# A change to a kernel

A Trainium2 kernel in Tile for eight cores. Each change is traced through the code before it is run; then its result is given, and at the end why.

## The inputs

From the reference program:

~~~python
kernel_name = 'mk_metaformer_d1_conv_nhwc768_r2_e43b19'
~~~

The reference program's inputs, by name, type and shape, before any split over the cores:

~~~text
x: bfloat16 [4, 32, 32, 384]
L0_conv_in_proj_w: bfloat16 [384, 384]
L0_conv_conv_w: bfloat16 [192, 1, 3, 3]
L0_conv_conv_b: bfloat16 [192]
L0_conv_x_proj_w: bfloat16 [4, 56, 192]
L0_conv_dt_projs_w: bfloat16 [4, 192, 24]
L0_conv_dt_projs_b: bfloat16 [4, 192]
L0_conv_A_logs: bfloat16 [768, 16]
L0_conv_Ds: bfloat16 [768]
L0_conv_out_norm_g: bfloat16 [192]
L0_conv_out_norm_b: bfloat16 [192]
L0_conv_out_proj_w: bfloat16 [384, 192]
L0_ffn_Wg: bfloat16 [8, 384]
L0_ffn_bg: bfloat16 [8]
L0_ffn_W1: bfloat16 [8, 469, 384]
L0_ffn_W2: bfloat16 [8, 469, 384]
L0_ffn_W3: bfloat16 [8, 384, 469]
~~~

## The kernel

This version passes the check below. Parts that the changes do not touch are left out, as marked.

~~~python
import numpy as np
import concourse.bass as bass
import concourse.tile as tile
from concourse import mybir
from concourse.libnrt import PhysicalAddress
from concourse.replica_groups import get_dma_mask_from_physical, get_hbm_peer, logical_to_physical_core_id
BF = mybir.dt.bfloat16
F32 = mybir.dt.float32
I32 = mybir.dt.int32
A = mybir.AluOpType
AF = mybir.ActivationFunctionType
AX = mybir.AxisListType
DS = bass.ds
GROUPS = [list(range(8))]
D = 384
DI = 192
N = 16
R = 24
L = 1024
F = 469
E = 8
NBLK = 15
NP = 8
BS = 64
NT = 8
PB = ("core_a", "core_b")
ALL = ("core_a", "core_b", "hbm")
def input_shard_spec():
    return {
        "x": (PB, None, None, None),
        "L0_conv_x_proj_w": ("hbm", None, None),
        "L0_conv_dt_projs_w": ("hbm", None, None),
        "L0_conv_dt_projs_b": ("hbm", None),
        "L0_conv_A_logs": ("hbm", None),
        "L0_conv_Ds": ("hbm",),
        "L0_ffn_W1": (ALL, None, None),
        "L0_ffn_W2": (ALL, None, None),
        "L0_ffn_W3": (ALL, None, None),
    }
def _consts(nc):
# ... lines 41 to 45 left out
    i64 = np.tile(np.eye(64, dtype=np.float32), (2, 2))
    io = np.tile(np.arange(128, dtype=np.float32)[None, :], (128, 1))
# ... lines 48 to 50 left out
    bst = np.tile(blks, (128, 1))
    erow = np.tile((8.0 - np.arange(8, dtype=np.float32))[None, :], (128, 1))
    thr = np.tile((BS * np.arange(NT, dtype=np.float32))[None, :], (128, 1))
# ... lines 54 to 56 left out
def _rank_addr(arm, r):
    base = arm.logical - arm.logical % 8
    return PhysicalAddress.from_phys(logical_to_physical_core_id(base + r, arm.node_id_4, trn_type="TRN2"))
def kernel(tc, ins, outs):
    nc = tc.nc
    V, G, S, T, SY = nc.vector, nc.gpsimd, nc.scalar, nc.tensor, nc.sync
    ins = {k: v[tuple(slice(None) for _ in v.shape)] for k, v in ins.items()}
    out = outs[0][:, :, :, :]
    xin = ins["x"].rearrange("b h w d -> (b h w) d")
    pid = nc.partition_id()
    par = pid % 2
    cblk, cmisc = _consts(nc)
    def psview(t, n):
        return t[:].rearrange("p (a b) -> p a b", b=n)
    def gsplit(t):
        return t[:].rearrange("p (q c) -> p c q", c=8)
    import contextlib
    st = contextlib.ExitStack()
    with st:
        P = st.enter_context(tc.sbuf_pool(name="keep", bufs=1))
        PS = st.enter_context(tc.psum_pool(name="ps", bufs=2))
        DR = st.enter_context(tc.tile_pool(name="dr", bufs=1, space=bass.MemoryType.DRAM))
        mid = contextlib.ExitStack()
        M = mid.enter_context(tc.sbuf_pool(name="mid", bufs=1))
        pro = contextlib.ExitStack()
        Q = pro.enter_context(tc.sbuf_pool(name="pro", bufs=1))
        man = contextlib.ExitStack()
        man.enter_context(tc.manual_schedule())
        x_sb = P.tile([128, 8, D], BF, name="x_sb")
        cb = P.tile([128, 640], BF, name="cb")
        wip = Q.tile([128, 3, D], BF, name="wip")
        cwn = Q.tile([128, 2, 9], BF, name="cwn")
        cbias = P.tile([128, 2], BF, name="cbias")
        wx = Q.tile([56, 2, DI], BF, name="wx")
        wdt = Q.tile([128, 2, 2, R], BF, name="wdt")
        alog = P.tile([128, 3, N], BF, name="alog")
        dsb = P.tile([128, 3, 1], BF, name="dsb")
        dtb = P.tile([128, 3, 1], BF, name="dtb")
        msc = P.tile([128, NP + NBLK + 8 + NT], F32, name="msc")
        gbc = P.tile([128, DI], BF, name="gbc")
        bbc = P.tile([128, DI], BF, name="bbc")
        bgb = P.tile([1, E], BF, name="bgb")
        wgn = P.tile([8, D], BF, name="wgn")
        won = P.tile([128, 3, DI], BF, name="won")
        def load_t(q, dst, src2d):
            v = src2d.rearrange("(k d) n -> d k n", k=2)
            q.dma_start(dst[:, 0:2, :], v[0:128])
            q.dma_start(dst[0:64, 2, :], v[128:192, 0])
            q.dma_start(dst[64:128, 2, :], v[128:192, 1])
        S.dma_start(cb[:], cblk[:, :])
        load_t(G, alog, ins["L0_conv_A_logs"])
        G.dma_start(wip[:], ins["L0_conv_in_proj_w"].rearrange("(a p) d -> p a d", p=128))
        for c in range(8):
            (S if c % 2 else SY).dma_start(x_sb[:, c, :], xin[DS((par * (7 - 2 * c) + c) * 128, 128), :])
        scr = P.tile([128, 1], F32, name="scr")
        eps6 = P.tile([128, 1], F32, name="eps6")
        eps5 = P.tile([128, 1], F32, name="eps5")
        wz = Q.tile([128, 512], BF, name="wz")
        V.memset(eps5[:], 1e-5)
        V.memset(eps6[:], 1e-6)
        V.memset(wz[:], 0.0)
        def preload(fn):
            S.activation(scr[:], eps5[:], fn)
        preload(AF.Exp)
        cw_in = ins["L0_conv_conv_w"].rearrange("d a h w -> d (a h w)")
        cbv = ins["L0_conv_conv_b"].unsqueeze(1)
        G.dma_start(cwn[:, 0, :], cw_in[0:128, :])
# ... lines 124 to 140 left out
        ident, tri, i2 = cb[:, 0:128], cb[:, 256:384], cb[:, 384:512]
        i64, iota = cb[:, 384:448], cb[:, 512:640]
        perm = P.tile([128, 128], BF, name="perm")
        ones = P.tile([128, 128], BF, name="ones")
        onesf = P.tile([128, 128], F32, name="onesf")
        G.memset(ones[:], 1.0)
        G.memset(onesf[:], 1.0)
        WP = 4608
        wall = P.tile([128, E, WP], BF, name="wall")
        wallf = wall[:].rearrange("p e f -> p (e f)")
        xs = [P.tile([128, L], BF, name=f"xs{i}") for i in range(3)]
        dt01 = M.tile([128, 2, L], F32, name="dt01", tag="dt01")
        dt2 = M.tile([128, L], F32, name="dt2")
        dt = [dt01[:, 0, :], dt01[:, 1, :], dt2[:]]
        dtuT = M.tile([128, 3, 8, 128], BF, name="dtuT")
        dgs = [[M.tile([128, 8, 64], BF, name=f"dg{k}_{n}") for n in range(N)] for k in range(2)]
        am = M.tile([128, 3, N], F32, name="am")
        sz = M.tile([128, 4, DI], BF, name="sz")
        wn = M.tile([128, 4, D], BF, name="wn")
        bT = M.tile([128, 2, 8, N], F32, name="bT")
        bTb = M.tile([128, 2, 8, N], BF, name="bTb")
        dsd = M.tile([128, 3, 128], BF, name="dsd")
        gz = P.tile([128, 4, DI], BF, name="gz")
        bz = P.tile([128, 4, DI], BF, name="bz")
        woT0 = P.tile([128, D], BF, name="woT0")
        woT1 = P.tile([64, D], BF, name="woT1")
        wgT = P.tile([128, 3, E], BF, name="wgT")
        yk0 = P.tile([128, 512], BF, name="yk0")
        ys0 = P.tile([128, 512], BF, name="ys0")
        yk1 = P.tile([128, 512], BF, name="yk1")
        ys1 = P.tile([128, 512], BF, name="ys1")
        yr0 = P.tile([128, 512], BF, name="yr0")
        yr1 = P.tile([128, 512], BF, name="yr1")
        cdr = DR.tile([2, N, L], BF, name="cdr")
        LA = 10
        def build_dg(k, n, eng):
            d = dgs[k][n]
            if eng is S:
                for c in range(8):
                    S.mul(d[:, c, :], i64, bT[:, k, c, n:n + 1])
            else:
                eng.tensor_mul(d[:], i64.unsqueeze(1).to_broadcast([128, 8, 64]),
                               bTb[:, k, :, n].unsqueeze(2).to_broadcast([128, 8, 64]))
        dtus = {}
        def mul_dtu(t, eng):
            dtus[t] = M.tile([128, L], BF, name="dtu", tag="dtu")
            eng.tensor_mul(dtus[t][:], dt[t], xs[t][:])
        def trans_dtu(t, cp):
            for g in range(2):
                pt = PS.tile([128, 512], BF, name="ptu", tag="m")
                for c in range(4):
                    T.transpose(pt[:, c * 128:(c + 1) * 128], gsplit(dtus[t])[:, 4 * g + c], ident)
                cp(dtuT[:, t, 4 * g:4 * g + 4, :].rearrange("p c d -> p (c d)"), pt[:])
        with pro:
            W = pro.enter_context(tc.sbuf_pool(name="prow", bufs=2))
            ea = W.tile([128, 3, N], F32, name="ea")
            G.tensor_scalar(ea[:], alog[:], 80.0, None, A.min)
            S.activation(ea[:], ea[:], AF.Exp)
            preload(AF.Sqrt)
            G.tensor_scalar(am[:], ea[:], -1.0, None, A.mult)
            pwz = PS.tile([128, 512], F32, name="pwz", tag="m")
            for i in range(10):
                T.matmul(pwz[:], wz[:, 0:128], wz[:], start=True, stop=True)
            xhp = [Q.tile([128, 34, 34], BF, name="xhp0"), Q.tile([128, 34, 34], BF, name="xhp1")]
            G.memset(xhp[0][:], 0.0)
            G.memset(xhp[1][:], 0.0)
            wxT0 = Q.tile([128, 2, 64], BF, name="wxT0")
            wxT1 = Q.tile([128, 2, 64], BF, name="wxT1")
            G.memset(wxT0[:], 0.0)
            G.memset(wxT1[:], 0.0)
            G.memset(wn[64:128, 3, :], 0.0)
            wiT = Q.tile([128, 3, D], BF, name="wiT")
            wiD = Q.tile([128, 3, 128], BF, name="wiD")
            def wi_prep():
                for kt in range(3):
                    pt = PS.tile([128, 3, 128], BF, name="pt", tag="b")
                    for a in range(3):
                        T.transpose(pt[:, a, :], wip[:, a, kt * 128:(kt + 1) * 128], ident)
                    S.copy(wiT[:, kt, :], pt[:].rearrange("p a b -> p (a b)"))
                    G.tensor_copy(wiD[:, kt, :].rearrange("p (a b) -> p a b", a=2),
                                  wiT[:, kt, 128:192].unsqueeze(1).to_broadcast([128, 2, 64]))
            st6 = Q.tile([128, 8, 6], F32, name="st6")
            mv = Q.tile([128, 8, 2], F32, name="mv")
            rs = Q.tile([128, 8], F32, name="rs")
            xn = Q.tile([128, 8, D], BF, name="xn")
            xnT = Q.tile([128, 3, L], BF, name="xnT")
            cwr = Q.tile([128, 2, 2, 9], BF, name="cwr")
            cws = Q.tile([128, 2, 9], BF, name="cws")
            cds = Q.tile([128, 2, 9, 128], BF, name="cds")
            for t in range(2):
                G.tensor_copy(cwr[:, 0, t, :], cwn[:, t, :])
                G.tensor_copy(cwr[:, 1, t, :], cwn[:, t, ::-1])
            G.tensor_copy(cws[:].rearrange("p a b -> p (a b)"),
                          cwr[:, DS(par, 1), :, :].rearrange("p o a b -> p (o a b)"))
            for t, pat in ((0, ident), (1, i2)):
                G.tensor_mul(cds[:, t], pat.unsqueeze(1).to_broadcast([128, 9, 128]),
                             cws[:, t, :].unsqueeze(2).to_broadcast([128, 9, 128]))
            def norm(q):
                V.reciprocal(rs[:, 2 * q:2 * q + 2], rs[:, 2 * q:2 * q + 2])
                for c in (2 * q, 2 * q + 1):
                    V.tensor_scalar(xn[:, c, :], x_sb[:, c, :], mv[:, c, 0:1], rs[:, c:c + 1],
                                    A.subtract, A.mult)
            def warm(n):
                for _ in range(n):
                    T.matmul(pwz[:, 0:128], wz[:, 0:128], wz[:, 0:128], start=True, stop=True)
            def stat(q):
                qs = slice(2 * q, 2 * q + 2)
                for c in (2 * q, 2 * q + 1):
                    V.bn_stats(st6[:, c, :], x_sb[:, c, :])
                for c in (2 * q, 2 * q + 1):
                    V.bn_aggr(mv[:, c, :], st6[:, c, :])
                S.activation(rs[:, qs], mv[:, qs, 1], AF.Sqrt, bias=eps6[:])
            def xtr(c):
                pt = PS.tile([128, 3, 128], F32, name="ptx", tag="m")
                for kt in range(3):
                    T.matmul(pt[:, kt, :], xn[:, c, kt * 128:(kt + 1) * 128], perm[:], start=True, stop=True)
                (S.copy if c < 5 or c == 6 else V.tensor_copy)(xnT[:, :, c * 128:(c + 1) * 128], pt[:])
            def inproj(m, hf):
                hs = slice(hf * 512, (hf + 1) * 512)
                for kt in range(3):
                    T.matmul(pxh[m][:, hs], wiT[:, kt, 0:128] if m == 0 else wiD[:, kt, :],
                             xnT[:, kt, hs], start=kt == 0, stop=kt == 2)
                (S.copy if m else V.tensor_copy)(
                    xhp[m][:, 1 + 16 * hf:17 + 16 * hf, 1:33],
                    pxh[m][:, hs].rearrange("p (h w) -> p h w", w=32))
            stat(0)
            warm(20)
            wi_prep()
            stat(1)
            V.tensor_copy(perm[:], cb[:, 0:256].rearrange("p (a b) -> p a b", a=2)[:, DS(par, 1), :].rearrange("p a b -> p (a b)"))
            stat(2)
            norm(0)
            warm(8)
            pwd = PS.tile([128, L], BF, name="pwd", tag="b")
            pw, pd = pwd[:, 0:512], pwd[:, 512:1024]
# ... lines 276 to 279 left out
            wdtT = Q.tile([R, 2, DI], BF, name="wdtT")
            for k in range(2):
                T.transpose(pd[0:R, k * DI:k * DI + 128], wdt[:, k, 0, :], ident)
                T.transpose(pd[0:R, k * DI + 128:k * DI + DI], wdt[0:64, k, 1, :], ident[0:64, 0:64])
            warm(6)
            xtr(0)
            xtr(1)
            warm(8)
            stat(3)
            norm(1)
            preload(AF.Silu)
            xtr(2)
            xtr(3)
            warm(8)
            norm(2)
            norm(3)
            xtr(4)
            xtr(5)
            for (d0, d1, s0) in ((0, 24, 0), (32, 48, 40), (48, 64, 24)):
                n = d1 - d0
                V.tensor_copy(wxT0[:, :, d0:d1],
                              pw[:, 0:128].rearrange("p (k c) -> p k c", k=2)[:, :, s0:s0 + n])
                for k in range(2):
                    r = slice(64 * k, 64 * k + 64)
                    V.tensor_copy(wxT1[r, k, d0:d1], pw[r, 128 + k * 64 + s0:128 + k * 64 + s0 + n])
            V.tensor_copy(wdtT[:].rearrange("p a b -> p (a b)"), pd[0:R, 0:2 * DI])
            pxh = {1: PS.tile([128, L], F32, name="pxh1", tag="b")}
            inproj(1, 0)
            xtr(6)
            xtr(7)
            pxh[0] = PS.tile([128, L], F32, name="pxh0", tag="b")
            inproj(1, 1)
            inproj(0, 0)
            inproj(0, 1)
            pc2 = PS.tile([128, L], F32, name="pc2", tag="acc", bufs=1)
            for tp in range(9):
                kh, kw = tp // 3, tp % 3
                for hf in range(2):
                    gr = slice(64 * hf, 64 * hf + 64)
                    T.matmul(pc2[:, hf * 512:(hf + 1) * 512], cds[gr, 1, tp, :],
                             xhp[1][gr, kh + 16 * hf:kh + 16 * hf + 16, kw:kw + 32],
                             start=tp == 0, stop=tp == 8)
            pc = PS.tile([128, L], F32, name="pc", tag="b")
            for hf in range(2):
                for tp in range(9):
                    kh, kw = tp // 3, tp % 3
                    T.matmul(pc[:, hf * 512:(hf + 1) * 512], cds[:, 0, tp, :],
                             xhp[0][:, kh + 16 * hf:kh + 16 * hf + 16, kw:kw + 32],
                             start=tp == 0, stop=tp == 8)
            pz = PS.tile([128, L], F32, name="pz", tag="acc", bufs=1)
            pzv = psview(pz, 256)
            for c in range(4):
                for kt in range(3):
                    T.matmul(pzv[:, c, 0:DI], xnT[:, kt, c * 128:(c + 1) * 128], wiT[:, kt, DI:2 * DI],
                             start=kt == 0, stop=kt == 2)
            S.activation(xs[2][0:64, :], pc2[0:64, :], AF.Silu, bias=cbias[0:64, 1:2])
            S.activation(xs[2][64:128, :].rearrange("p (w h) -> p h w", w=32),
                         pc2[64:128, :].rearrange("p (h w) -> p h w", w=32),
                         AF.Silu, bias=cbias[64:128, 1:2])
            for hf in range(2):
                hs = slice(hf * 512, (hf + 1) * 512)
                S.activation(xs[0][:, hs], pc[:, hs], AF.Silu, bias=cbias[:, 0:1])
                V.tensor_copy(xs[1][:].rearrange("p (w h) -> p w h", w=32)[:, :, 16 * hf:16 * hf + 16],
                              xs[0][:, hs].rearrange("p (h w) -> p w h", w=32))
            S.activation(sz[:], pzv[:, :, 0:DI], AF.Silu)
            preload(AF.Softplus)
            dc = [Q.tile([48, L], BF, name=f"dc{k}") for k in range(2)]
            pdc = {}
            def xproj(k):
                pb = PS.tile([48, L], F32, name="pdc", tag="b")
                kr = slice(64 * k, 64 * k + 64)
                for hf in range(2):
                    hs = slice(hf * 512, (hf + 1) * 512)
                    T.matmul(pb[:, hs], wxT0[:, k, 0:48], xs[k][:, hs], start=True, stop=False)
                    T.matmul(pb[:, hs], wxT1[kr, k, 0:48], xs[2][kr, hs], start=False, stop=True)
                pdc[k] = pb
            def dc_copy(k, cp):
                for hf in range(2):
                    hs = slice(hf * 512, (hf + 1) * 512)
                    cp(dc[k][:, hs], pdc[k][:, hs])
                SY.dma_start(cdr[k, :, :], dc[k][32:48, :])
            def bproj(k):
                pB = PS.tile([128, 512], F32, name="pB", tag="m")
                pBv = pB[:, 0:128].rearrange("p (c n) -> p c n", c=8)
                pB2 = PS.tile([128, 512], F32, name="pB2", tag="m")
                pB2v = pB2[:, 0:128].rearrange("p (c n) -> p c n", c=8)
                kr = slice(64 * k, 64 * k + 64)
                for c in range(8):
                    T.matmul(pBv[:, c, :], gsplit(xs[k])[:, c], wxT0[:, k, 48:64], start=True, stop=True)
                for c in range(8):
                    T.matmul(pB2v[:, c, :], gsplit(xs[2])[kr, c], wxT1[kr, k, 48:64], start=True, stop=True)
                bt1 = W.tile([128, 128], F32, name="bt1")
                V.tensor_copy(bt1[:], pB[:, 0:128])
                V.tensor_add(bT[:, k].rearrange("p c n -> p (c n)"), bt1[:], pB2[:, 0:128])
                G.tensor_copy(bTb[:, k], bT[:, k])
            def dtproj(t):
                pb = PS.tile([128, L], F32, name="pdt", tag="b")
                for hf in range(2):
                    hs = slice(hf * 512, (hf + 1) * 512)
                    if t < 2:
                        T.matmul(pb[:, hs], wdtT[:, t, 0:128], dc[t][0:R, hs], start=True, stop=True)
                    else:
                        T.matmul(pb[0:64, hs], wdtT[:, 0, 128:192], dc[0][0:R, hs], start=True, stop=True)
                        T.matmul(pb[64:128, hs], wdtT[:, 1, 128:192], dc[1][0:R, hs], start=True, stop=True)
                S.activation(dt[t], pb[:], AF.Softplus, bias=dtb[:, t, :])
# ... lines 385 to 388 left out
            dc_copy(1, S.copy)
            bproj(0)
            mul_dtu(0, V)
            build_dg(0, 0, V)
            build_dg(0, 1, V)
# ... lines 394 to 401 left out
        with scn:
            W = scn.enter_context(tc.sbuf_pool(name="scw", bufs=3, reuse_waits="tile"))
            accs = {}
            def add(t, src, lhs, first, last):
                acc = accs[t // 2]
                for hf in range(2):
                    hs = slice(hf * 512, (hf + 1) * 512)
                    if t != 1:
                        T.matmul(acc[:, hs], lhs, src[:, hs], start=first, stop=last)
                    else:
                        tr = src[:].rearrange("p (w h) -> p h w", w=32)[:, 16 * hf:16 * hf + 16, :]
                        T.matmul(acc[:, hs].rearrange("p (h w) -> p h w", w=32), lhs, tr, start=False, stop=last)
            NQ = 4
            cbts, das, pbs, hcs = {}, {}, {}, {}
            def stage_a(u):
                t, n = divmod(u, N)
                if n % NQ == 0:
                    cbt = W.tile([128, NQ, L], BF, name="cbt", tag="cbt", bufs=2)
# ... lines 420 to 425 left out
                da = W.tile([128, L], F32, name="da", bufs=3)
                das[u] = da
                S.activation(da[:], dt[t], AF.Exp, scale=am[:, t, n:n + 1])
            def stage_b(u):
                t, n = divmod(u, N)
                pb = PS.tile([128, L], F32, name="pbb", tag="b")
# ... lines 432 to 443 left out
            def stage_c(u):
                t, n = divmod(u, N)
                h = W.tile([128, L], BF, name="h", bufs=3)
                V.tensor_tensor_scan(h[:], das[u][:], pbs[u][:], 0.0, A.mult, A.add)
                hc = W.tile([128, L], BF, name="hc", bufs=4)
                hcs[u] = hc
                dve = n in (4, 9, 14) if t < 2 else n == 15
                (V if dve else G).tensor_mul(hc[:], h[:], cbts[u // NQ][:, n % NQ, :])
            def stage_d(u):
                t, n = divmod(u, N)
                if n == 0 and t != 1:
                    accs[t // 2] = PS.tile([128, L], F32, name="acc", tag="acc", bufs=1)
                if n == 0:
                    add(t, xs[t], dsd[:, t, :], t != 1, False)
                add(t, hcs[u], ident, False, n == N - 1 and t > 0)
                if t == 1 and n == N - 1:
                    acc = accs[0]
                    S.copy(yk0[:], acc[:, 0:512])
                    S.copy(ys0[:], acc[:, 512:1024][:, ::-1])
            def prep12(i, key):
                w_ = wn
                SY.dma_start(w_[:, 0:3, :], ins[key][0, 0:384, :].rearrange("(a p) d -> p a d", p=128))
                SY.dma_start(w_[0:85, 3, :], ins[key][0, 384:469, :])
                return w_
            def prep12t(w_, i, kt):
                pt = PS.tile([128, 512], BF, name="ptw", tag="m")
                for a in range(4):
                    T.transpose(pt[:, a * 128:(a + 1) * 128], w_[:, a, kt * 128:(kt + 1) * 128], ident)
                mp = W.tile([128, 512], BF, name="mp", bufs=3)
                S.copy(mp[:], pt[:])
                hold["p"] = (mp, i * 1536 + kt * 512, 512)
            def prep3():
                w_ = wn[:].rearrange("p a d -> p (a d)").rearrange("p (a f) -> p a f", a=3)
                SY.dma_start(w_[:, :, 0:F], ins["L0_ffn_W3"][0].rearrange("(a p) f -> p a f", p=128))
                return w_
            def prep3t(w_, ft):
                pt = PS.tile([128, 512], BF, name="ptw3", tag="m")
                for a in range(3):
                    T.transpose(pt[:, a * 128:(a + 1) * 128], w_[:, a, ft * 128:(ft + 1) * 128], ident)
                mp = W.tile([128, 512], BF, name="mp", bufs=3)
                S.copy(mp[:, 0:D], pt[:, 0:D])
                hold["p"] = (mp, 3072 + ft * D, D)
            wcc = contextlib.ExitStack()
            def open_w():
                hold["cc"] = wcc.enter_context(
                    tc.collective(replica_groups=GROUPS, shared_outs=[wall[:]], sems=1))
                hold["inc"] = 0
            def send_w(last=False):
                mp, c0, cn = hold["p"]
                cc = hold["cc"]
                hold["inc"] += cc.remote_dma_broadcast_einops(
                    wall[:, :, c0:c0 + cn], mp[:, 0:cn], remote_sem=cc.sems[0], repeat="R p f -> S p R f")
                if last:
                    cc.wait_inc(cc.sems[0], hold["inc"], acquire=[wall[:]])
                    wcc.close()
            def tail_w():
                pw2 = PS.tile([128, 512], BF, name="pw2", tag="m")
# ... lines 501 to 503 left out
                pw3 = PS.tile([128, 512], BF, name="pw3", tag="m")
# ... lines 505 to 507 left out
                pw4 = PS.tile([128, 512], BF, name="pw4", tag="m")
# ... lines 509 to 512 left out
            extra = {}
            def at(u, fn):
                assert u not in extra
                extra[u] = fn
# ... lines 517 to 537 left out
            def open_y(yr, name):
                hold["yr"] = yr
                hold["y"] = ycc.enter_context(
                    tc.collective(replica_groups=GROUPS, shared_outs=[yr[:]], sems=1, stream=name))
            def send_y(ys):
                cc, yr = hold["y"], hold["yr"]
                inc = 0
                for arm in tc.SwitchCoreId([mybir.EngineType.Pool], n=128):
                    peer = get_hbm_peer(arm.pa)
                    inc = peer.peer_dma_mask.bit_count()
                    cc.remote_dma(yr[:], ys[:], remote_sem=cc.sems[0], pid=peer.peer_pid,
                                  routing_id=peer.peer_routing_id, dma_engine_mask=peer.peer_dma_mask)
                cc.wait_inc(cc.sems[0], inc, acquire=[yr[:]])
                ycc.close()
# ... lines 552 to 554 left out
            NU = 3 * N
# ... lines 556 to 576 left out
            preload(AF.Sqrt)
            acc = accs[1]
            av = acc[64:128, :].rearrange("p (w h) -> p h w", w=32)
            S.copy(ys1[0:64, :], acc[0:64, 512:1024][:, ::-1])
# ... lines 581 to 585 left out
        X = st.enter_context(tc.sbuf_pool(name="ffn", bufs=1, reuse_waits="tile"))
        W = st.enter_context(tc.sbuf_pool(name="ffw", bufs=2, reuse_waits="tile"))
        py = PS.tile([128, L], F32, name="py", tag="b")
# ... lines 589 to 597 left out
        s6 = X.tile([128, 8, 6], F32, name="s6")
        mvt = X.tile([128, 8, 2], F32, name="mvt")
        rt = X.tile([128, 8], F32, name="rt")
        nbt = X.tile([128, 8], F32, name="nbt")
        def stats(i0, n, srcs):
            for c in range(n):
                V.bn_stats(s6[:, i0 + c, :], srcs[c])
            for c in range(n):
                V.bn_aggr(mvt[:, i0 + c, :], s6[:, i0 + c, :])
            sl = slice(i0, i0 + n)
            S.activation(rt[:, sl], mvt[:, sl, 1], AF.Sqrt, bias=eps5[:])
        def recip(i0, n):
            sl = slice(i0, i0 + n)
            V.reciprocal(rt[:, sl], rt[:, sl])
            V.scalar_tensor_tensor(nbt[:, sl], mvt[:, sl, 0], -1.0, rt[:, sl], A.mult, A.mult)
        oal = X.tile([128, 4, E, D], BF, name="oal")
        G.memset(oal[:], 0.0)
        yn = X.tile([128, 4, DI], BF, name="yn")
        vv = X.tile([128, 4, DI], BF, name="vv")
        pv = PS.tile([128, L], F32, name="pv", tag="b")
        vT0 = X.tile([128, 512], BF, name="vT0")
        vT1 = X.tile([64, 512], BF, name="vT1")
# ... lines 620 to 627 left out
        for hf in range(2):
# ... lines 629 to 637 left out
        for hf in range(2):
# ... lines 639 to 641 left out
            po = PS.tile([128, 2, 512], F32, name="po", tag="b")
# ... lines 643 to 649 left out
        x1 = X.tile([128, 4, D], F32, name="x1")
        x2 = X.tile([128, 4, D], BF, name="x2")
        x2T = X.tile([128, 3, 512], BF, name="x2T")
        def ln2(hf):
            stats(4 + 2 * hf, 2, [po1[hf][:, c, 0:D] for c in range(2)])
        def x2n(hf):
            recip(4 + 2 * hf, 2)
            for cc_ in range(2):
                c, i = 2 * hf + cc_, 4 + 2 * hf + cc_
                if cc_ == 0:
                    V.tensor_scalar(x2[:, c, :], po1[hf][:, cc_, 0:D], mvt[:, i, 0:1], rt[:, i:i + 1],
                                    A.subtract, A.mult)
                else:
                    S.activation(x2[:, c, :], po1[hf][:, cc_, 0:D], AF.Identity, scale=rt[:, i:i + 1],
                                 bias=nbt[:, i:i + 1])
        pg = PS.tile([128, 512], F32, name="pg", tag="acc", bufs=1)
        for hf in range(2):
            ln2(hf)
        for hf in range(2):
            x2n(hf)
            for cc_ in range(2):
                c = 2 * hf + cc_
                cs = slice(c * 128, (c + 1) * 128)
                pt = PS.tile([128, 3, 128], BF, name="ptx2", tag="m")
# ... lines 674 to 676 left out
        for hf in range(2):
            S.copy(x1[:, 2 * hf:2 * hf + 2, :], po1[hf][:, :, 0:D])
        preload(AF.Silu)
        for c in range(4):
# ... lines 681 to 685 left out
        mx = X.tile([128, 4], F32, name="mx")
        V.tensor_reduce(mx[:], lg, AX.X, A.max)
        eq = X.tile([128, 4, E], F32, name="eq")
# ... lines 689 to 691 left out
        m2 = X.tile([128, 4], F32, name="m2")
        V.tensor_reduce(m2[:], eq[:], AX.X, A.max)
        oh = X.tile([128, 4, E], BF, name="oh")
        V.tensor_tensor(oh[:], eq[:], m2[:].unsqueeze(2).to_broadcast([128, 4, E]), A.is_equal)
        pr = PS.tile([128, 512], F32, name="pr", tag="m")
# ... lines 697 to 703 left out
        nbk = X.tile([128, E, NT], F32, name="nbk")
        V.tensor_tensor(nbk[:], pr[:, 32:40].unsqueeze(2).to_broadcast([128, E, NT]),
                        thr.unsqueeze(1).to_broadcast([128, E, NT]), A.is_gt)
        nb = X.tile([128, E], F32, name="nb")
        V.tensor_reduce(nb[:], nbk[:], AX.X, A.add)
        cum = X.tile([128, E], F32, name="cum")
        V.tensor_tensor_scan(cum[:], onesf[:, 0:E], nb[:], 0.0, A.mult, A.add)
        off = X.tile([128, E], F32, name="off")
        V.tensor_sub(off[:], cum[:], nb[:])
        rk = X.tile([128, 4, E], F32, name="rk")
# ... lines 714 to 716 left out
        pos = X.tile([128, 4], F32, name="pos")
        V.tensor_reduce(pos[:], rk[:], AX.X, A.add)
        order = [NP - 1] + list(range(NP - 1))
        def pmb(j):
            t_ = W.tile([128, 4, 128], BF, name="pm", bufs=3)
            for c in range(4):
                V.tensor_scalar(t_[:, c, :], iota, float(128 * j), pos[:, c:c + 1], A.add, A.is_equal)
            return t_
        pms = {order[0]: pmb(order[0])}
        bst = msc[0:1, NP:NP + NBLK]
        ge = X.tile([1, NBLK, E], F32, name="ge")
        V.tensor_tensor(ge[:], bst.unsqueeze(2).to_broadcast([1, NBLK, E]),
                        cum[0:1, :].unsqueeze(1).to_broadcast([1, NBLK, E]), A.is_ge)
        ef = X.tile([1, NBLK], F32, name="ef")
        V.tensor_reduce(ef[:], ge[:], AX.X, A.add)
        ei = X.tile([1, NBLK], I32, name="ei")
        V.tensor_scalar(ei[:], ef[:], 7.0, None, A.min)
        pms[order[1]] = pmb(order[1])
        dgp = X.tile([128, 4, 128], F32, name="dgp")
        for c in range(4):
            G.tensor_scalar(dgp[:, c, :], ident, pos[:, c:c + 1], None, A.mult)
        osl = X.tile([128, NP, D], BF, name="osl")
        pmT = X.tile([128, NP, 512], BF, name="pmT")
        posb = X.tile([128, 512], F32, name="posb")
        pacc = PS.tile([128, 2, 512], F32, name="pacc", tag="acc", bufs=1)
        xgs, evs, hhs, hts, wst = {}, {}, {}, {}, {}
        def st_w(j):
            e1 = V.value_load(ei[0:1, 2 * j + 1:2 * j + 2], min_val=0, max_val=7)
            w12 = W.tile([128, 3072], BF, name="w12", bufs=2)
            w3 = W.tile([128, 4 * D], BF, name="w3", bufs=3)
            V.tensor_copy(w12[:], wall[:, DS(e1, 1), 0:3072].rearrange("p a b -> p (a b)"))
            e2 = G.value_load(ei[0:1, 2 * j + 1:2 * j + 2], min_val=0, max_val=7)
            G.tensor_copy(w3[:], wall[:, DS(e2, 1), 3072:WP].rearrange("p a b -> p (a b)"))
            wst[j] = (w12, w3)
        def st_g(j):
            pt = PS.tile([128, 3, 128], F32, name="pxg", tag="m")
            for kt in range(3):
                for c in range(4):
                    T.matmul(pt[:, kt, :], x2[:, c, kt * 128:(kt + 1) * 128], pms[j][:, c, :],
                             start=c == 0, stop=c == 3)
            xgs[j] = W.tile([128, 3, 128], BF, name="xg", bufs=2)
            S.copy(xgs[j][:], pt[:])
        def par2(j):
            return order.index(j) % 2
        def rows(j):
            return 64 * min(2, NBLK - 2 * j)
        def st_u(j):
# ... lines 764 to 766 left out
            ph = PS.tile([128, 2, 512], F32, name="ph", tag="b")
# ... lines 768 to 775 left out
            sh = W.tile([128, F], BF, name="sh")
            S.activation(sh[0:n], ph[0:n, 0, 0:F], AF.Silu)
            hhs[j] = W.tile([128, 512], BF, name="hh")
            V.tensor_mul(hhs[j][0:n, 0:F], sh[0:n], ph[0:n, 1, 0:F])
        def st_x(j):
            n = rows(j)
            pt = PS.tile([128, 4, 128], BF, name="phT", tag="m")
            for ft in range(4):
                fn = min(128, F - ft * 128)
                T.transpose(pt[0:fn, ft, 0:n], hhs[j][0:n, ft * 128:ft * 128 + fn], ident[0:n, 0:n])
            hts[j] = W.tile([128, 4, 128], BF, name="hT")
            fl = F - 384
            V.tensor_copy(hts[j][:, 0:3, 0:n], pt[:, 0:3, 0:n])
            S.copy(hts[j][0:fl, 3, 0:n], pt[0:fl, 3, 0:n])
        def st_d(j):
            n = rows(j)
            for ft in range(4):
                fn = min(128, F - ft * 128)
                T.matmul(pacc[0:64, par2(j), 0:D], hts[j][0:fn, ft, 0:64],
                         wallf[0:fn, DS(evs[j] + (3072 + ft * D), D)], start=ft == 0, stop=ft == 3)
                if n > 64:
                    T.matmul(pacc[64:128, par2(j), 0:D], hts[j][0:fn, ft, 64:128],
                             wst[j][1][0:fn, ft * D:(ft + 1) * D], start=ft == 0, stop=ft == 3)
            S.copy(osl[0:n, j, :], pacc[0:n, par2(j), 0:D])
        st_g(order[0])
        for k in range(NP + 2):
# ... lines 802 to 809 left out
            if k == 0:
                ppb = PS.tile([128, 512], F32, name="ppb", tag="m")
# ... lines 812 to 817 left out
            if 0 <= k - 1 < NP:
                j = order[k - 1]
                dis = W.tile([128, 512], F32, name="dis")
                S.activation(dis[:], posb[:], AF.Abs, bias=msc[:, j:j + 1])
                S.activation(pmT[:, j, :], dis[:], AF.Relu, scale=-1.0, bias=1.0)
        om = X.tile([128, 4, D], BF, name="om")
        ov = out.rearrange("b h w d -> (b h w) d").rearrange("(b c p) d -> c p b d", c=8, p=128)
        with tc.collective(replica_groups=GROUPS, shared_outs=[oal[:]], sems=4, stream="out") as cc:
            for c in range(4):
                po = PS.tile([128, 512], F32, name="pof", tag="m")
# ... lines 828 to 832 left out
            for arm in tc.SwitchCoreId([mybir.EngineType.Pool], n=512):
# ... lines 834 to 838 left out
                for c in range(4):
                    cc.remote_dma(oal[:, c, rank, :], om[:, c, :], remote_sem=cc.sems[c], pid=dst.pnc,
                                  routing_id=dst.rid, dma_engine_mask=mask)
                    if rank == 0:
                        cc.wait_inc(cc.sems[c], total, acquire=[oal[:, c]])
        man.close()
        for c in range(4):
# ... lines 846 to 849 left out
~~~

## The check

Each version is built for the chip and then run in the instruction-level simulator with its race detector on. The run must end, and the outputs must be finite and agree with the reference within bounds. A version can fail by a data race, a semaphore race, a deadlock, NaN or inf, wrong values, a read of memory that it has not written, or a refusal by the build. The simulator fills memory that was never written with NaN and refuses most reads of bytes that still belong to an earlier tile. Tile gives a tile its slot at its first write; tiles of one tag take their slots in the order in which the code first writes them, while other ready work may be reordered; a deadlock over slots is found when the kernel is built.

## Change 1, to the kernel above

~~~diff
--- before.py
+++ after.py
@@ -104,17 +104,18 @@
             q.dma_start(dst[0:64, 2, :], v[128:192, 0])
             q.dma_start(dst[64:128, 2, :], v[128:192, 1])
         S.dma_start(cb[:], cblk[:, :])
+        G.dma_start(wip[:], ins["L0_conv_in_proj_w"].rearrange("(a p) d -> p a d", p=128))
         load_t(G, alog, ins["L0_conv_A_logs"])
-        G.dma_start(wip[:], ins["L0_conv_in_proj_w"].rearrange("(a p) d -> p a d", p=128))
         for c in range(8):
-            (S if c % 2 else SY).dma_start(x_sb[:, c, :], xin[DS((par * (7 - 2 * c) + c) * 128, 128), :])
+            (S if c in (1, 3) else SY).dma_start(x_sb[:, c, :], xin[DS((par * (7 - 2 * c) + c) * 128, 128), :])
         scr = P.tile([128, 1], F32, name="scr")
-        eps6 = P.tile([128, 1], F32, name="eps6")
         eps5 = P.tile([128, 1], F32, name="eps5")
         wz = Q.tile([128, 512], BF, name="wz")
         V.memset(eps5[:], 1e-5)
-        V.memset(eps6[:], 1e-6)
         V.memset(wz[:], 0.0)
+        xhp = [Q.tile([128, 34, 34], BF, name="xhp0"), Q.tile([128, 34, 34], BF, name="xhp1")]
+        V.memset(xhp[1][:], 0.0)
+        V.memset(xhp[0][:], 0.0)
         def preload(fn):
             S.activation(scr[:], eps5[:], fn)
         preload(AF.Exp)
@@ -143,8 +144,6 @@
         perm = P.tile([128, 128], BF, name="perm")
         ones = P.tile([128, 128], BF, name="ones")
         onesf = P.tile([128, 128], F32, name="onesf")
-        G.memset(ones[:], 1.0)
-        G.memset(onesf[:], 1.0)
         WP = 4608
         wall = P.tile([128, E, WP], BF, name="wall")
         wallf = wall[:].rearrange("p e f -> p (e f)")
@@ -194,21 +193,13 @@
         with pro:
             W = pro.enter_context(tc.sbuf_pool(name="prow", bufs=2))
             ea = W.tile([128, 3, N], F32, name="ea")
-            G.tensor_scalar(ea[:], alog[:], 80.0, None, A.min)
-            S.activation(ea[:], ea[:], AF.Exp)
-            preload(AF.Sqrt)
-            G.tensor_scalar(am[:], ea[:], -1.0, None, A.mult)
-            pwz = PS.tile([128, 512], F32, name="pwz", tag="m")
+            pwd = PS.tile([128, 2 * L], BF, name="pwd", tag="acc", bufs=1)
+            pw, pd = pwd[:, 0:512], pwd[:, 512:1024]
+            pwz = pwd[:, 1024:2048].bitcast(F32)
             for i in range(10):
-                T.matmul(pwz[:], wz[:, 0:128], wz[:], start=True, stop=True)
-            xhp = [Q.tile([128, 34, 34], BF, name="xhp0"), Q.tile([128, 34, 34], BF, name="xhp1")]
-            G.memset(xhp[0][:], 0.0)
-            G.memset(xhp[1][:], 0.0)
+                T.matmul(pwz, wz[:, 0:128], wz[:], start=True, stop=True)
             wxT0 = Q.tile([128, 2, 64], BF, name="wxT0")
             wxT1 = Q.tile([128, 2, 64], BF, name="wxT1")
-            G.memset(wxT0[:], 0.0)
-            G.memset(wxT1[:], 0.0)
-            G.memset(wn[64:128, 3, :], 0.0)
             wiT = Q.tile([128, 3, D], BF, name="wiT")
             wiD = Q.tile([128, 3, 128], BF, name="wiD")
             def wi_prep():
@@ -217,8 +208,8 @@
                     for a in range(3):
                         T.transpose(pt[:, a, :], wip[:, a, kt * 128:(kt + 1) * 128], ident)
                     S.copy(wiT[:, kt, :], pt[:].rearrange("p a b -> p (a b)"))
-                    G.tensor_copy(wiD[:, kt, :].rearrange("p (a b) -> p a b", a=2),
-                                  wiT[:, kt, 128:192].unsqueeze(1).to_broadcast([128, 2, 64]))
+                    S.copy(wiD[:, kt, :].rearrange("p (a b) -> p a b", a=2),
+                           pt[:, 1, 64:128].unsqueeze(1).to_broadcast([128, 2, 64]))
             st6 = Q.tile([128, 8, 6], F32, name="st6")
             mv = Q.tile([128, 8, 2], F32, name="mv")
             rs = Q.tile([128, 8], F32, name="rs")
@@ -227,19 +218,6 @@
             cwr = Q.tile([128, 2, 2, 9], BF, name="cwr")
             cws = Q.tile([128, 2, 9], BF, name="cws")
             cds = Q.tile([128, 2, 9, 128], BF, name="cds")
-            for t in range(2):
-                G.tensor_copy(cwr[:, 0, t, :], cwn[:, t, :])
-                G.tensor_copy(cwr[:, 1, t, :], cwn[:, t, ::-1])
-            G.tensor_copy(cws[:].rearrange("p a b -> p (a b)"),
-                          cwr[:, DS(par, 1), :, :].rearrange("p o a b -> p (o a b)"))
-            for t, pat in ((0, ident), (1, i2)):
-                G.tensor_mul(cds[:, t], pat.unsqueeze(1).to_broadcast([128, 9, 128]),
-                             cws[:, t, :].unsqueeze(2).to_broadcast([128, 9, 128]))
-            def norm(q):
-                V.reciprocal(rs[:, 2 * q:2 * q + 2], rs[:, 2 * q:2 * q + 2])
-                for c in (2 * q, 2 * q + 1):
-                    V.tensor_scalar(xn[:, c, :], x_sb[:, c, :], mv[:, c, 0:1], rs[:, c:c + 1],
-                                    A.subtract, A.mult)
             def warm(n):
                 for _ in range(n):
                     T.matmul(pwz[:, 0:128], wz[:, 0:128], wz[:, 0:128], start=True, stop=True)
@@ -249,30 +227,51 @@
                     V.bn_stats(st6[:, c, :], x_sb[:, c, :])
                 for c in (2 * q, 2 * q + 1):
                     V.bn_aggr(mv[:, c, :], st6[:, c, :])
-                S.activation(rs[:, qs], mv[:, qs, 1], AF.Sqrt, bias=eps6[:])
+                G.tensor_scalar(rs[:, qs], mv[:, qs, 1], 1e-6, -0.5, A.add, A.pow)
+            def norm(q):
+                for c in (2 * q, 2 * q + 1):
+                    V.tensor_scalar(xn[:, c, :], x_sb[:, c, :], mv[:, c, 0:1], rs[:, c:c + 1],
+                                    A.subtract, A.mult)
             def xtr(c):
                 pt = PS.tile([128, 3, 128], F32, name="ptx", tag="m")
                 for kt in range(3):
                     T.matmul(pt[:, kt, :], xn[:, c, kt * 128:(kt + 1) * 128], perm[:], start=True, stop=True)
-                (S.copy if c < 5 or c == 6 else V.tensor_copy)(xnT[:, :, c * 128:(c + 1) * 128], pt[:])
+                S.copy(xnT[:, :, c * 128:(c + 1) * 128], pt[:])
             def inproj(m, hf):
                 hs = slice(hf * 512, (hf + 1) * 512)
                 for kt in range(3):
                     T.matmul(pxh[m][:, hs], wiT[:, kt, 0:128] if m == 0 else wiD[:, kt, :],
                              xnT[:, kt, hs], start=kt == 0, stop=kt == 2)
-                (S.copy if m else V.tensor_copy)(
-                    xhp[m][:, 1 + 16 * hf:17 + 16 * hf, 1:33],
-                    pxh[m][:, hs].rearrange("p (h w) -> p h w", w=32))
+            def xh_copy(m, hf, cp):
+                hs = slice(hf * 512, (hf + 1) * 512)
+                cp(xhp[m][:, 1 + 16 * hf:17 + 16 * hf, 1:33],
+                   pxh[m][:, hs].rearrange("p (h w) -> p h w", w=32))
+            pzs = {}
+            def zproj(q):
+                pzs[q] = PS.tile([128, 2, 256], F32, name="pz", tag="m")
+                for i in range(2):
+                    c = 2 * q + i
+                    for kt in range(3):
+                        T.matmul(pzs[q][:, i, 0:DI], xnT[:, kt, c * 128:(c + 1) * 128], wiT[:, kt, DI:2 * DI],
+                                 start=kt == 0, stop=kt == 2)
+            def zsilu(q):
+                S.activation(sz[:, 2 * q:2 * q + 2, :], pzs[q][:, :, 0:DI], AF.Silu)
+            V.tensor_copy(perm[:], cb[:, 0:256].rearrange("p (a b) -> p a b", a=2)[:, DS(par, 1), :].rearrange("p a b -> p (a b)"))
             stat(0)
+            V.tensor_scalar(ea[:], alog[:], 80.0, None, A.min)
+            S.activation(ea[:], ea[:], AF.Exp)
+            preload(AF.Silu)
+            stat(1)
+            norm(0)
+            stat(2)
+            norm(1)
             warm(20)
             wi_prep()
-            stat(1)
-            V.tensor_copy(perm[:], cb[:, 0:256].rearrange("p (a b) -> p a b", a=2)[:, DS(par, 1), :].rearrange("p a b -> p (a b)"))
-            stat(2)
-            norm(0)
-            warm(8)
-            pwd = PS.tile([128, L], BF, name="pwd", tag="b")
-            pw, pd = pwd[:, 0:512], pwd[:, 512:1024]
+            for c in range(4):
+                xtr(c)
+                warm(4)
+            stat(3)
+            norm(2)
             for k in range(2):
                 T.transpose(pw[:, k * 64:k * 64 + 56], wx[:, k, 0:128], ident[0:56, 0:56])
             T.transpose(pw[0:64, 128:184], wx[:, 0, 128:192], ident[0:56, 0:56])
@@ -281,20 +280,38 @@
             for k in range(2):
                 T.transpose(pd[0:R, k * DI:k * DI + 128], wdt[:, k, 0, :], ident)
                 T.transpose(pd[0:R, k * DI + 128:k * DI + DI], wdt[0:64, k, 1, :], ident[0:64, 0:64])
-            warm(6)
-            xtr(0)
-            xtr(1)
-            warm(8)
-            stat(3)
-            norm(1)
-            preload(AF.Silu)
-            xtr(2)
-            xtr(3)
-            warm(8)
-            norm(2)
+            for t in range(2):
+                G.tensor_copy(cwr[:, 0, t, :], cwn[:, t, :])
+                G.tensor_copy(cwr[:, 1, t, :], cwn[:, t, ::-1])
+            G.tensor_copy(cws[:].rearrange("p a b -> p (a b)"),
+                          cwr[:, DS(par, 1), :, :].rearrange("p o a b -> p (o a b)"))
+            for t, pat in ((1, i2), (0, ident)):
+                G.tensor_mul(cds[:, t], pat.unsqueeze(1).to_broadcast([128, 9, 128]),
+                             cws[:, t, :].unsqueeze(2).to_broadcast([128, 9, 128]))
+            G.memset(wxT0[:], 0.0)
+            G.memset(wxT1[:], 0.0)
+            G.tensor_scalar(am[:], ea[:], -1.0, None, A.mult)
+            G.memset(wn[64:128, 3, :], 0.0)
+            G.memset(ones[:], 1.0)
+            G.memset(onesf[:], 1.0)
             norm(3)
+            pxh = {1: PS.tile([128, L], F32, name="pxh1", tag="b"),
+                   0: PS.tile([128, L], F32, name="pxh0", tag="b")}
+            inproj(1, 0)
             xtr(4)
             xtr(5)
+            inproj(0, 0)
+            xtr(6)
+            xtr(7)
+            warm(4)
+            xh_copy(1, 0, V.tensor_copy)
+            xh_copy(0, 0, V.tensor_copy)
+            zproj(0)
+            inproj(1, 1)
+            xh_copy(1, 1, S.copy)
+            inproj(0, 1)
+            xh_copy(0, 1, V.tensor_copy)
+            zproj(1)
             for (d0, d1, s0) in ((0, 24, 0), (32, 48, 40), (48, 64, 24)):
                 n = d1 - d0
                 V.tensor_copy(wxT0[:, :, d0:d1],
@@ -303,14 +320,8 @@
                     r = slice(64 * k, 64 * k + 64)
                     V.tensor_copy(wxT1[r, k, d0:d1], pw[r, 128 + k * 64 + s0:128 + k * 64 + s0 + n])
             V.tensor_copy(wdtT[:].rearrange("p a b -> p (a b)"), pd[0:R, 0:2 * DI])
-            pxh = {1: PS.tile([128, L], F32, name="pxh1", tag="b")}
-            inproj(1, 0)
-            xtr(6)
-            xtr(7)
-            pxh[0] = PS.tile([128, L], F32, name="pxh0", tag="b")
-            inproj(1, 1)
-            inproj(0, 0)
-            inproj(0, 1)
+            zsilu(0)
+            zsilu(1)
             pc2 = PS.tile([128, L], F32, name="pc2", tag="acc", bufs=1)
             for tp in range(9):
                 kh, kw = tp // 3, tp % 3
@@ -319,29 +330,21 @@
                     T.matmul(pc2[:, hf * 512:(hf + 1) * 512], cds[gr, 1, tp, :],
                              xhp[1][gr, kh + 16 * hf:kh + 16 * hf + 16, kw:kw + 32],
                              start=tp == 0, stop=tp == 8)
-            pc = PS.tile([128, L], F32, name="pc", tag="b")
-            for hf in range(2):
-                for tp in range(9):
-                    kh, kw = tp // 3, tp % 3
-                    T.matmul(pc[:, hf * 512:(hf + 1) * 512], cds[:, 0, tp, :],
-                             xhp[0][:, kh + 16 * hf:kh + 16 * hf + 16, kw:kw + 32],
-                             start=tp == 0, stop=tp == 8)
-            pz = PS.tile([128, L], F32, name="pz", tag="acc", bufs=1)
-            pzv = psview(pz, 256)
-            for c in range(4):
-                for kt in range(3):
-                    T.matmul(pzv[:, c, 0:DI], xnT[:, kt, c * 128:(c + 1) * 128], wiT[:, kt, DI:2 * DI],
-                             start=kt == 0, stop=kt == 2)
             S.activation(xs[2][0:64, :], pc2[0:64, :], AF.Silu, bias=cbias[0:64, 1:2])
             S.activation(xs[2][64:128, :].rearrange("p (w h) -> p h w", w=32),
                          pc2[64:128, :].rearrange("p (h w) -> p h w", w=32),
                          AF.Silu, bias=cbias[64:128, 1:2])
             for hf in range(2):
                 hs = slice(hf * 512, (hf + 1) * 512)
-                S.activation(xs[0][:, hs], pc[:, hs], AF.Silu, bias=cbias[:, 0:1])
+                pc = PS.tile([128, 512], F32, name="pc", tag="m")
+                for tp in range(9):
+                    kh, kw = tp // 3, tp % 3
+                    T.matmul(pc[:], cds[:, 0, tp, :],
+                             xhp[0][:, kh + 16 * hf:kh + 16 * hf + 16, kw:kw + 32],
+                             start=tp == 0, stop=tp == 8)
+                S.activation(xs[0][:, hs], pc[:], AF.Silu, bias=cbias[:, 0:1])
                 V.tensor_copy(xs[1][:].rearrange("p (w h) -> p w h", w=32)[:, :, 16 * hf:16 * hf + 16],
                               xs[0][:, hs].rearrange("p (h w) -> p w h", w=32))
-            S.activation(sz[:], pzv[:, :, 0:DI], AF.Silu)
             preload(AF.Softplus)
             dc = [Q.tile([48, L], BF, name=f"dc{k}") for k in range(2)]
             pdc = {}
@@ -350,8 +353,10 @@
                 kr = slice(64 * k, 64 * k + 64)
                 for hf in range(2):
                     hs = slice(hf * 512, (hf + 1) * 512)
-                    T.matmul(pb[:, hs], wxT0[:, k, 0:48], xs[k][:, hs], start=True, stop=False)
-                    T.matmul(pb[:, hs], wxT1[kr, k, 0:48], xs[2][kr, hs], start=False, stop=True)
+                    T.matmul(pb[:, hs], wxT1[kr, k, 0:48], xs[2][kr, hs], start=True, stop=False)
+                for hf in range(2):
+                    hs = slice(hf * 512, (hf + 1) * 512)
+                    T.matmul(pb[:, hs], wxT0[:, k, 0:48], xs[k][:, hs], start=False, stop=True)
                 pdc[k] = pb
             def dc_copy(k, cp):
                 for hf in range(2):
@@ -386,11 +391,11 @@
             dc_copy(0, V.tensor_copy)
             xproj(1)
             dtproj(0)
-            dc_copy(1, S.copy)
+            dc_copy(1, V.tensor_copy)
             bproj(0)
+            build_dg(0, 0, G)
+            build_dg(0, 1, G)
             mul_dtu(0, V)
-            build_dg(0, 0, V)
-            build_dg(0, 1, V)
             for n in range(2, 8):
                 build_dg(0, n, G)
             dtproj(1)
@@ -574,7 +579,7 @@
                     extra[u]()
             stage_d(NU - 2)
             stage_d(NU - 1)
-            preload(AF.Sqrt)
+            preload(AF.Silu)
             acc = accs[1]
             av = acc[64:128, :].rearrange("p (w h) -> p h w", w=32)
             S.copy(ys1[0:64, :], acc[0:64, 512:1024][:, ::-1])
@@ -605,13 +610,11 @@
             for c in range(n):
                 V.bn_aggr(mvt[:, i0 + c, :], s6[:, i0 + c, :])
             sl = slice(i0, i0 + n)
-            S.activation(rt[:, sl], mvt[:, sl, 1], AF.Sqrt, bias=eps5[:])
+            G.tensor_scalar(rt[:, sl], mvt[:, sl, 1], 1e-5, -0.5, A.add, A.pow)
         def recip(i0, n):
             sl = slice(i0, i0 + n)
-            V.reciprocal(rt[:, sl], rt[:, sl])
             V.scalar_tensor_tensor(nbt[:, sl], mvt[:, sl, 0], -1.0, rt[:, sl], A.mult, A.mult)
         oal = X.tile([128, 4, E, D], BF, name="oal")
-        G.memset(oal[:], 0.0)
         yn = X.tile([128, 4, DI], BF, name="yn")
         vv = X.tile([128, 4, DI], BF, name="vv")
         pv = PS.tile([128, L], F32, name="pv", tag="b")
@@ -665,6 +668,7 @@
         pg = PS.tile([128, 512], F32, name="pg", tag="acc", bufs=1)
         for hf in range(2):
             ln2(hf)
+        G.memset(oal[:], 0.0)
         for hf in range(2):
             x2n(hf)
             for cc_ in range(2):
@@ -676,7 +680,6 @@
                 (S.copy if cc_ else V.tensor_copy)(x2T[:, :, cs], pt[:])
         for hf in range(2):
             S.copy(x1[:, 2 * hf:2 * hf + 2, :], po1[hf][:, :, 0:D])
-        preload(AF.Silu)
         for c in range(4):
             T.matmul(pg[:, c * 8:c * 8 + 8], ones[0:1, :], bgb[:], start=True, stop=False)
             for kt in range(3):
~~~

### Trace

1. The diff, hunk by hunk.
 - The `wip` load moves ahead of `alog`, the x loads are split again between S and SY, `eps6` goes, and V memsets `xhp` early.
 - The `ones` and `onesf` memsets move later on G.
 - `pwd` becomes a [128, 2048] BF tile, tag "acc", holding `pw`, `pd` and a bitcast `pwz`. The `ea` clamp moves to V.
 - `wiD` is now copied by S from PSUM `pt[:, 1, 64:128]`, not from `wiT[:, kt, 128:192]`.
 - `stat` uses a G `pow`. The `cwr`/`cws`/`cds` work moves, and `inproj` is split from `xh_copy`.
 - z moves to two tag "m" tiles with `zproj` and `zsilu`. `pc` becomes two half tiles, tag "m".
 - `xproj` runs its `wxT1` products first. `dc_copy(1)` goes to V, and `build_dg(0, 0/1)` goes to G.
 - In the tail, `stats` uses `pow`, the reciprocal goes, and the `oal` memset and the preloads move.

2. DMA and early memsets. Eight x chunks are still loaded: 1 and 3 on S, the rest on SY. `xhp` is in `Q`, open at that point, and V zeroes all 34x34 positions before any `xh_copy` writes the interior. The borders read by the convolutions are therefore written. `eps6` had one printed reader, in `stat`, and that reader is gone.

3. Does the PSUM layout still fit? Tag "m": [128, 512] F32 is 2 KiB, 2 slots, 2 banks. Tag "b": 4 KiB, 2 slots, 4 banks. Tag "acc": `pwd` is 2048 x 2 = 4096 bytes, 1 slot, 2 banks. The sum is 8 banks. `pw` covers bytes 0..1023 and `pd` 1024..2047, both in the first bank. `pwz` starts at byte 2048 and is 512 F32, exactly the second bank. A warm matmul with `start=True` clears bits only in its own bank, as the Trainium skill's PSUM page states, so the transposes in `pw` are untouched.

4. Can the slots deadlock? `pc2` takes the only "acc" slot after the last printed reads of `pwd` (`wxT0`, `wxT1`, `wdtT` copies on V) and the last `warm(4)`. Those V copies need transposes already issued on T and memsets already issued on G. In tag "b", three `pt` tiles are drained by S, then `pxh1` and `pxh0` fill both slots. Their final readers are `xh_copy(1, 1, S.copy)` and `xh_copy(0, 1, V.tensor_copy)`, before `xproj` asks for one. In tag "m", `xtr(6)` and `xtr(7)` are drained by S. `pz` 0 and 1 then hold both slots until `zsilu(0)` and `zsilu(1)`, and `pc` is first written after them. No cycle appears.

5. `inproj(1, 0)` reads `xnT[:, kt, 0:512]`, from `xtr(0)` to `xtr(3)`. `inproj(1, 1)` reads 512:1024, from `xtr(4)` to `xtr(7)`, issued earlier. `norm(2)` precedes `xtr(4)` and `norm(3)` precedes `xtr(6)`. Every read has its writer.

6. Each `pz` tile is [128, 2, 256] F32 = 2 KiB, one bank. Column group 0 ends with `stop` before group 1 starts at column 256. The second `start` clears bits, not data, and group 0 accumulates no more. Tokens 0..511 still land in `sz[:, 0:4, :]`.

7. `rs` is now (var + 1e-6)^-0.5 on G. Its operands `mv` and `rs` are SBUF, legal for G, and the separate reciprocal is removed from `norm`, so the value is the same quantity. The tail likewise: `rt` holds the inverse root and `recip` now only forms `nbt`. Variance plus epsilon is positive, so `pow` gives no NaN.

8. `wiD` is the next operand to check. Before, it was `wiT[:, kt, 128:192]` repeated twice. `wiT[:, kt, :]` is `pt[:].rearrange("p a b -> p (a b)")` with b = 128, so flat index f is a = f // 128, b = f % 128. Flat 128 is (1, 0) and flat 191 is (1, 63). The same data in `pt` is `pt[:, 1, 0:64]`.

9. The new line reads `pt[:, 1, 64:128]`: flat 128 + 64 = 192 up to 255. Could another index in the load shift this? `wip` is "(a p) d -> p a d" with p = 128, so transpose a = 1 puts in_proj rows 128..255 in columns 0..127. Columns 64..127 are rows 192..255. With DI = 192, rows 0..191 feed the convolution branch and rows 192..383 feed z, as `zproj` confirms with `wiT[:, kt, DI:2 * DI]`. So `wiD` receives z rows 192..255 for every kt (0, 1, 2).

10. Does anything undo it? `inproj(1, hf)` uses `wiD[:, kt, :]` into `pxh[1]`, then `xhp[1]`, then `pc2` with `cds[gr, 1, ...]`, then `xs[2]` for both directions. The filters come from `cw_in` channels 128..191 and are not moved. `inproj(0)` uses `wiT[:, kt, 0:128]`, so rows 128..191 now enter no product. 64 of 192 channels are computed from the wrong weights, on every core.

11. How far does it spread? `xs[2]` enters `xproj` through `wxT1`, hence dt and C of all channels, and `bproj`, hence B, and the scan and the direct term. The mixer output then goes through norms and expert selection. The numbers stay finite.

12. `xproj`: `pb[:, hs]` for hf 0 and 1 are separate banks. `wxT1` starts each and `wxT0` adds with `start=False`, so the sum is kept.

13. `pc` per half: nine taps accumulate into one bank, S reads it, and the second half uses the other slot. `xs[0]` and `xs[1]` are fully written.

14. G order: `wxT0` and `wxT1` are memset before V's copies, and `bTb` is written on G before `build_dg(0, 0, G)` on the same partitions, so no core reads another core's share. `oal` is zeroed before the collective opens over it, far ahead of the remote writes. `am` is formed before the first `stage_a`.

15. Weighing. The slots, banks and moved writers close on the printed lines. Remaining risk lies in builder handling of `pow` on G and of the PSUM bitcast, neither shown to be a fault. The `wiD` slice is certain on every schedule: finite data for the wrong 64 channels, which should push the output away from the reference beyond its bounds. The forecast is wrong values.

Verdict before the run: it gives wrong values (chance of passing: 4 in 100).

### Result

The version was refused by the build.

~~~text
AssertionError: tensor_scalar on nc.gpsimd: op0=add and op1=pow must each be one of bypass, add, subtract, mult, max, min, is_equal, is_gt, is_ge, is_le, is_lt, the Pool engine's TENSOR_SCALAR op set (neuron-cc: NCC_IXCG966 "Instruction engine check failed (Pool)"; a bit-vector op pair is a Vector-engine-only form there, NCC_IBIR766). not_equal and the bit-vector ops run on nc.vector.tensor_scalar; divide, pow, mod and abs_max on neither engine's tensor_scalar
~~~

## Why change 1 failed

Another version passed the same check. Against the failing version (the hunks that bear on the fault; 7 others are left out):

~~~diff
--- before.py
+++ after.py
@@ -104,21 +104,25 @@
             q.dma_start(dst[0:64, 2, :], v[128:192, 0])
             q.dma_start(dst[64:128, 2, :], v[128:192, 1])
         S.dma_start(cb[:], cblk[:, :])
+        load_t(G, alog, ins["L0_conv_A_logs"])
         G.dma_start(wip[:], ins["L0_conv_in_proj_w"].rearrange("(a p) d -> p a d", p=128))
-        load_t(G, alog, ins["L0_conv_A_logs"])
-        for c in range(8):
-            (S if c in (1, 3) else SY).dma_start(x_sb[:, c, :], xin[DS((par * (7 - 2 * c) + c) * 128, 128), :])
+        ea = Q.tile([128, 3, N], F32, name="ea")
+        G.tensor_scalar(ea[:], alog[:], 80.0, None, A.min)
         scr = P.tile([128, 1], F32, name="scr")
         eps5 = P.tile([128, 1], F32, name="eps5")
+        eps6 = P.tile([128, 1], F32, name="eps6")
+        def preload(fn):
+            S.activation(scr[:], eps5[:], fn)
+        V.memset(eps5[:], 1e-5)
+        preload(AF.Exp)
+        for c in range(8):
+            (S if c in (4, 6) else SY).dma_start(x_sb[:, c, :], xin[DS((par * (7 - 2 * c) + c) * 128, 128), :])
         wz = Q.tile([128, 512], BF, name="wz")
-        V.memset(eps5[:], 1e-5)
+        V.memset(eps6[:], 1e-6)
         V.memset(wz[:], 0.0)
         xhp = [Q.tile([128, 34, 34], BF, name="xhp0"), Q.tile([128, 34, 34], BF, name="xhp1")]
         V.memset(xhp[1][:], 0.0)
         V.memset(xhp[0][:], 0.0)
-        def preload(fn):
-            S.activation(scr[:], eps5[:], fn)
-        preload(AF.Exp)
         cw_in = ins["L0_conv_conv_w"].rearrange("d a h w -> d (a h w)")
         cbv = ins["L0_conv_conv_b"].unsqueeze(1)
         G.dma_start(cwn[:, 0, :], cw_in[0:128, :])
@@ -209,7 +214,7 @@
                         T.transpose(pt[:, a, :], wip[:, a, kt * 128:(kt + 1) * 128], ident)
                     S.copy(wiT[:, kt, :], pt[:].rearrange("p a b -> p (a b)"))
                     S.copy(wiD[:, kt, :].rearrange("p (a b) -> p a b", a=2),
-                           pt[:, 1, 64:128].unsqueeze(1).to_broadcast([128, 2, 64]))
+                           pt[:, 1, 0:64].unsqueeze(1).to_broadcast([128, 2, 64]))
             st6 = Q.tile([128, 8, 6], F32, name="st6")
             mv = Q.tile([128, 8, 2], F32, name="mv")
             rs = Q.tile([128, 8], F32, name="rs")
@@ -227,8 +246,9 @@
                     V.bn_stats(st6[:, c, :], x_sb[:, c, :])
                 for c in (2 * q, 2 * q + 1):
                     V.bn_aggr(mv[:, c, :], st6[:, c, :])
-                G.tensor_scalar(rs[:, qs], mv[:, qs, 1], 1e-6, -0.5, A.add, A.pow)
+                S.activation(rs[:, qs], mv[:, qs, 1], AF.Sqrt, bias=eps6[:])
             def norm(q):
+                V.reciprocal(rs[:, 2 * q:2 * q + 2], rs[:, 2 * q:2 * q + 2])
                 for c in (2 * q, 2 * q + 1):
                     V.tensor_scalar(xn[:, c, :], x_sb[:, c, :], mv[:, c, 0:1], rs[:, c:c + 1],
                                     A.subtract, A.mult)
@@ -610,11 +614,13 @@
             for c in range(n):
                 V.bn_aggr(mvt[:, i0 + c, :], s6[:, i0 + c, :])
             sl = slice(i0, i0 + n)
-            G.tensor_scalar(rt[:, sl], mvt[:, sl, 1], 1e-5, -0.5, A.add, A.pow)
+            S.activation(rt[:, sl], mvt[:, sl, 1], AF.Sqrt, bias=eps5[:])
         def recip(i0, n):
             sl = slice(i0, i0 + n)
+            V.reciprocal(rt[:, sl], rt[:, sl])
             V.scalar_tensor_tensor(nbt[:, sl], mvt[:, sl, 0], -1.0, rt[:, sl], A.mult, A.mult)
         oal = X.tile([128, 4, E, D], BF, name="oal")
+        G.memset(oal[:], 0.0)
         yn = X.tile([128, 4, DI], BF, name="yn")
         vv = X.tile([128, 4, DI], BF, name="vv")
         pv = PS.tile([128, L], F32, name="pv", tag="b")
~~~

The build stops on an operation that the Pool engine's `tensor_scalar` does not have. The changed `stat` issues `G.tensor_scalar(rs[:, qs], mv[:, qs, 1], 1e-6, -0.5, A.add, A.pow)`. The changed `stats` issues the same pair with `1e-5` into `rt`. The message gives the rule: both ops must come from bypass, add, subtract, mult, max, min and five comparisons. `add` is in that set and `pow` is not. By code order the first offending call is in `stat(0)`, though the message does not name the call, so that is likely rather than printed.

The message adds that `pow` runs on neither engine's `tensor_scalar`, so moving the call to `V` would also be refused.

The repair removes both uses. It restores `S.activation(..., AF.Sqrt, bias=eps6[:])` with `V.reciprocal` in `norm`, and the same form with `eps5` in `stats` and `recip`. It also brings back the `eps6` tile and its memset. This cures the fault: the inverse root is formed by operations that the build accepts, and no check is silenced.

A second fault stood behind the refusal. `pt[:, 1, 64:128]` feeds `wiD` with in_proj rows 192..255 in place of 128..191. The passing version reads `pt[:, 1, 0:64]`, so it does not have it. The wrong values it would give are not run.

On a chip. The build refuses this version, so no program exists and nothing reaches a chip.

The trace in hindsight. Step 7 went wrong. It says "Its operands `mv` and `rs` are SBUF, legal for G", which tests where the operands live and never whether the engine has the operation. It then judged the algebra of (var + 1e-6)^-0.5 and closed. Step 15 named the "builder handling of `pow` on G" as a risk, but set it aside as "neither shown to be a fault".

The printed code gave a warning, not proof. The diff replaced a `Sqrt` activation plus `V.reciprocal` with a new ALU op in two places. The other printed `G.tensor_scalar` calls use only `A.min` or `A.mult`, and `A.pow` appears nowhere in the printed lines of the earlier kernel. The exact op set is printed only in the message; a reader who knew it would have closed the case at that line.

Steps 8 to 10 hold: the index count is right, and the passing version changes exactly that slice. The ranking failed because a refusal by the build comes before any value is computed.

To carry over. When a change moves arithmetic to another engine's `tensor_scalar` or brings in a new ALU op, check each op against that engine's own op set as well as the memory of the operands. Rank a doubt of that kind ahead of a value fault, because the build meets it first.
